# Self-attention: a second buffer for the transposed probabilities in the last batch items, with the waits around it and the GpSimd order revised

A Trainium2 kernel in raw Bass, reviewed for correctness before it was run.

## The reference

~~~python
import numpy as np
import jax
import jax.numpy as jnp
def _softmax(x, axis=-1):
    return jax.nn.softmax(x, axis=axis)
def _gelu(x):
    return jax.nn.gelu(x, approximate=True)
def _silu(x):
    return jax.nn.silu(x)
def _sigmoid(x):
    return jax.nn.sigmoid(x)
def _layernorm(x, axis=-1, eps=1e-05):
    m = jnp.mean(x, axis=axis, keepdims=True)
    v = jnp.var(x, axis=axis, keepdims=True)
    return (x - m) / jnp.sqrt(v + eps)
def _scatter_add(tgt, idx, src, axis=0):
    return tgt.at[idx].add(src)
def _segment_sum(src, seg, n):
    return jax.ops.segment_sum(src, seg, n)
kernel_name = 'mk_decoder_postln_d1_seqx_r2_d645f7'
def setup_inputs(seed: int=0):
    np.random.seed(seed)
    _w = jnp.asarray
    def _rec_inputs():
        import jax
        import jax.numpy as jnp
        _rk = jax.random.key(seed)
        x = -0.003407 + 1.001 * jax.random.normal(jax.random.fold_in(_rk, 1), (32, 100, 512), jnp.float32)
        _lenS = 100 - jax.random.randint(jax.random.fold_in(_rk, 7), (32,), 0, max(1, 100 // 4) + 1, jnp.int32)
        _lenS2 = 722 - jax.random.randint(jax.random.fold_in(_rk, 8), (32,), 0, max(1, 722 // 4) + 1, jnp.int32)
        _ctx_1024P = jax.random.normal(jax.random.fold_in(_rk, 11), (32, 16, 512), jnp.float32)
        _ctx_1024c = jax.random.dirichlet(jax.random.fold_in(_rk, 511), 0.3 * jnp.ones((16,), jnp.float32), (32, 722))
        _ctx_1024t = jnp.einsum('bsk,bkd->bsd', _ctx_1024c, _ctx_1024P)
        _ctx_1024t = _ctx_1024t * jax.lax.rsqrt(jnp.mean(jnp.square(_ctx_1024t)) + 1e-12) * 0.953939
        ctx_1024 = -5.72187e-05 + 0.999849 * (_ctx_1024t + 0.3 * jax.random.normal(jax.random.fold_in(_rk, 611), (32, 722, 512), jnp.float32))
        return (x, ctx_1024)
    x, ctx_1024 = _rec_inputs()
    def _L0_attn_setup():
        import jax, jax.numpy as jnp
        import numpy as np
        B, N, D_IN, D_OUT, H = (2, 1024, 512, 512, 16)
        HEAD_DIM = D_OUT // H
        key = jax.random.key(seed)
        ks = jax.random.split(key, 8)
        s = 0.02
        return {'x': jax.random.normal(ks[0], (B, N, D_IN), dtype=jnp.float32), 'Wq': jax.random.normal(ks[1], (D_IN, D_OUT), dtype=jnp.float32) * s, 'Wk': jax.random.normal(ks[2], (D_IN, D_OUT), dtype=jnp.float32) * s, 'Wv': jax.random.normal(ks[3], (D_IN, D_OUT), dtype=jnp.float32) * s, 'Wo': jax.random.normal(ks[4], (D_OUT, D_OUT), dtype=jnp.float32) * s, 'bo': jnp.zeros((D_OUT,), dtype=jnp.float32), 'w': jax.random.uniform(ks[5], (H,), dtype=jnp.float32), 'v': jax.random.uniform(ks[6], (H,), dtype=jnp.float32)}
    _L0_attn_all = _L0_attn_setup()
    _L0_attn_in = {k: v for k, v in _L0_attn_all.items() if k in ('Wq', 'Wk', 'Wv', 'Wo', 'bo', 'w', 'v')}
    del _L0_attn_all
    def _L0_xattn_setup():
        import jax, jax.numpy as jnp
        import numpy as np
        import math
        HIDDEN = 512
        HEADS = 16
        HEAD_DIM = HIDDEN // HEADS
        B, LQ, LK = (8, 16, 4096)
        key = jax.random.key(seed)
        ks = jax.random.split(key, 8)
        s = 1.0 / math.sqrt(HIDDEN)
        return {'query': jax.random.normal(ks[0], (B, LQ, HIDDEN), jnp.float32), 'key': jax.random.normal(ks[1], (B, LK, HIDDEN), jnp.float32), 'value': jax.random.normal(ks[2], (B, LK, HIDDEN), jnp.float32), 'Wq': jax.random.normal(ks[3], (HIDDEN, HIDDEN), jnp.float32) * s, 'bq': jnp.zeros((HIDDEN,), jnp.float32), 'Wk': jax.random.normal(ks[4], (HIDDEN, HIDDEN), jnp.float32) * s, 'bk': jnp.zeros((HIDDEN,), jnp.float32), 'Wv': jax.random.normal(ks[5], (HIDDEN, HIDDEN), jnp.float32) * s, 'bv': jnp.zeros((HIDDEN,), jnp.float32), 'Wo': jax.random.normal(ks[6], (HIDDEN, HIDDEN), jnp.float32) * s, 'bo': jnp.zeros((HIDDEN,), jnp.float32)}
    _L0_xattn_all = _L0_xattn_setup()
    _L0_xattn_in = {k: v for k, v in _L0_xattn_all.items() if k in ('Wq', 'bq', 'Wk', 'bk', 'Wv', 'bv', 'Wo', 'bo')}
    del _L0_xattn_all
    def _L0_ffn_setup():
        import jax, jax.numpy as jnp
        import numpy as np
        DIM = 512
        HIDDEN = 1536
        SCALE = 1.0 / 127.0
        def _dequant(w_int, dtype):
            return w_int.astype(dtype) * jnp.asarray(SCALE, dtype)
        key = jax.random.key(seed)
        k_x, k_g, k_u, k_d = jax.random.split(key, 4)
        x = jax.random.normal(k_x, (4, 1024, DIM), dtype=jnp.float32)
        w_gate = jax.random.randint(k_g, (HIDDEN, DIM), -127, 128, dtype=jnp.int32)
        w_up = jax.random.randint(k_u, (HIDDEN, DIM), -127, 128, dtype=jnp.int32)
        w_down = jax.random.randint(k_d, (DIM, HIDDEN), -127, 128, dtype=jnp.int32)
        return {'x': x, 'w_gate': w_gate, 'w_up': w_up, 'w_down': w_down}
    _L0_ffn_all = _L0_ffn_setup()
    _L0_ffn_in = {k: v for k, v in _L0_ffn_all.items() if k in ('w_gate', 'w_up', 'w_down')}
    del _L0_ffn_all
    return {'x': x, 'ctx_1024': ctx_1024, 'L0_attn_Wq': _L0_attn_in['Wq'], 'L0_attn_Wk': _L0_attn_in['Wk'], 'L0_attn_Wv': _L0_attn_in['Wv'], 'L0_attn_Wo': _L0_attn_in['Wo'], 'L0_attn_bo': _L0_attn_in['bo'], 'L0_attn_w': _L0_attn_in['w'], 'L0_attn_v': _L0_attn_in['v'], 'L0_xattn_Wq': _L0_xattn_in['Wq'], 'L0_xattn_bq': _L0_xattn_in['bq'], 'L0_xattn_Wk': _L0_xattn_in['Wk'], 'L0_xattn_bk': _L0_xattn_in['bk'], 'L0_xattn_Wv': _L0_xattn_in['Wv'], 'L0_xattn_bv': _L0_xattn_in['bv'], 'L0_xattn_Wo': _L0_xattn_in['Wo'], 'L0_xattn_bo': _L0_xattn_in['bo'], 'L0_ffn_w_gate': _L0_ffn_in['w_gate'], 'L0_ffn_w_up': _L0_ffn_in['w_up'], 'L0_ffn_w_down': _L0_ffn_in['w_down']}
def reference(x, ctx_1024, L0_attn_Wq, L0_attn_Wk, L0_attn_Wv, L0_attn_Wo, L0_attn_bo, L0_attn_w, L0_attn_v, L0_xattn_Wq, L0_xattn_bq, L0_xattn_Wk, L0_xattn_bk, L0_xattn_Wv, L0_xattn_bv, L0_xattn_Wo, L0_xattn_bo, L0_ffn_w_gate, L0_ffn_w_up, L0_ffn_w_down):
    import jax
    import jax.numpy as jnp
    def _L0_attn_ref(x, Wq, Wk, Wv, Wo, bo, w, v):
        import jax, jax.numpy as jnp
        import numpy as np
        B, N, D_IN, D_OUT, H = (2, 1024, 512, 512, 16)
        HEAD_DIM = D_OUT // H
        b, n, _ = x.shape
        h = w.shape[0]
        hd = Wq.shape[1] // h
        def proj(W):
            return (x @ W).reshape(b, n, h, hd).transpose(0, 2, 1, 3)
        q, k, val = (proj(Wq), proj(Wk), proj(Wv))
        pos = jnp.arange(n)
        R = jnp.abs(pos[:, None] - pos[None, :]).astype(x.dtype)
        wv = w[:, None, None]
        vv = v[:, None, None]
        R_hat = (1.0 + jnp.exp(vv)) / (1.0 + jnp.exp(vv - wv * R))
        scores = jax.nn.relu(jnp.einsum('bhqd,bhkd->bhqk', q, k)) * R_hat[None]
        causal = jnp.triu(jnp.ones((n, n), dtype=bool), k=1)
        scores = jnp.where(causal[None, None], -jnp.inf, scores)
        attn = jax.nn.softmax(scores / np.sqrt(hd).astype(x.dtype), axis=-1)
        ctx = jnp.einsum('bhqk,bhkd->bhqd', attn, val)
        ctx = ctx.transpose(0, 2, 1, 3).reshape(b, n, h * hd)
        return ctx @ Wo + bo
    def _L0_xattn_ref(query, key, value, Wq, bq, Wk, bk, Wv, bv, Wo, bo):
        import jax, jax.numpy as jnp
        import numpy as np
        import math
        HIDDEN = 512
        HEADS = 16
        HEAD_DIM = HIDDEN // HEADS
        B, LQ, LK = (8, 16, 4096)
        b, lq, _ = query.shape
        lk = key.shape[1]
        q = (query @ Wq.T + bq).reshape(b, lq, HEADS, HEAD_DIM)
        k = (key @ Wk.T + bk).reshape(b, lk, HEADS, HEAD_DIM)
        v = (value @ Wv.T + bv).reshape(b, lk, HEADS, HEAD_DIM)
        scale = 1.0 / math.sqrt(HEAD_DIM)
        scores = jnp.einsum('bqhd,bkhd->bhqk', q * scale, k)
        probs = jax.nn.softmax(scores, axis=-1)
        attn = jnp.einsum('bhqk,bkhd->bqhd', probs, v).reshape(b, lq, HIDDEN)
        return attn @ Wo.T + bo
    def _L0_ffn_ref(x, w_gate, w_up, w_down):
        import jax, jax.numpy as jnp
        import numpy as np
        DIM = 512
        HIDDEN = 1536
        SCALE = 1.0 / 127.0
        def _dequant(w_int, dtype):
            return w_int.astype(dtype) * jnp.asarray(SCALE, dtype)
        wg = _dequant(w_gate, x.dtype)
        wu = _dequant(w_up, x.dtype)
        wd = _dequant(w_down, x.dtype)
        gate = jnp.einsum('bsd,hd->bsh', x, wg)
        up = jnp.einsum('bsd,hd->bsh', x, wu)
        h = jax.nn.silu(gate) * up
        return jnp.einsum('bsh,dh->bsd', h, wd)
    x = _layernorm(x + _L0_attn_ref(x, L0_attn_Wq, L0_attn_Wk, L0_attn_Wv, L0_attn_Wo, L0_attn_bo, L0_attn_w, L0_attn_v), axis=-1)
    x = _layernorm(x + _L0_xattn_ref(x, ctx_1024, ctx_1024, L0_xattn_Wq, L0_xattn_bq, L0_xattn_Wk, L0_xattn_bk, L0_xattn_Wv, L0_xattn_bv, L0_xattn_Wo, L0_xattn_bo), axis=-1)
    x = _layernorm(x + _L0_ffn_ref(x, L0_ffn_w_gate, L0_ffn_w_up, L0_ffn_w_down), axis=-1)
    return x
_drawn_inputs = setup_inputs
def setup_inputs(seed=0):
    import zlib
    import numpy as np
    out = dict(_drawn_inputs(seed))
    spreads = {'L0_attn_bo': (0.0, 0.1),
     'L0_xattn_bq': (0.0, 0.309),
     'L0_xattn_bk': (0.0, 0.8),
     'L0_xattn_bv': (0.0, 0.1),
     'L0_xattn_bo': (0.0, 0.1)}
    factors = {'L0_attn_Wq': 3.077, 'L0_attn_Wk': 3.061, 'L0_attn_w': 8.0, 'L0_attn_v': 8.0}
    for name, (base, spread) in spreads.items():
        noise = np.random.default_rng([zlib.crc32(name.encode()), seed]).standard_normal(out[name].shape)
        drawn = base * np.exp(spread * noise) if base else spread * noise
        out[name] = jnp.asarray(drawn.astype(out[name].dtype))
    for name, factor in factors.items():
        out[name] = (out[name] * factor).astype(out[name].dtype)
    return out
~~~

## The kernel before

This version passed the check below.

Parts that the change does not touch are left out, as marked.

~~~python
from contextlib import ExitStack
import math
import concourse.bass as bass
from concourse import mybir
B, T, S, D, H = 32, 100, 722, 512, 16
HD = D // H
F = 1536
P = 128
KD = D // P
KF = F // P
N = B * T
GT = 640
NG = N // GT
TT = GT // P
HALF = GT // 2
HALF_P = P // 2
QUADS = H // 4
QT = 4 * T
EPS = 1e-5
FSCALE = 1.0 / 127.0
ISQ = float(HD) ** -0.5
EXACT = 4096.0
MASK = 2.0 ** 100
FLOOR = 2.0 ** -90
FAR = -3.0e38
# ... lines 26 to 28 left out
ALU = mybir.AluOpType
ACT = mybir.ActivationFunctionType
AX = mybir.AxisListType
def wait(eng, sem, value):
    if isinstance(value, int) and value <= 0:
        return
    eng.wait_ge(sem, value)
# ... lines 36 to 42 left out
def products(pe, out, terms, chunks, lhs, rhs):
    last = None
    for k in range(chunks):
        for n, (a, b) in enumerate(terms):
            last = pe.matmul(out, lhs(a, k), rhs(b, k),
                             start=(k == 0 and n == 0), stop=(k == chunks - 1 and n == len(terms) - 1))
    return last
SPLIT = ((0, 0), (0, 1), (1, 0))
# ... lines 51 to 76 left out
    return load, high, low
def phase_self_attention(nc, sem, passed, xT, wq, wk, wv, w, v, v_d, o_d, x, bo, bq, x1_d, cq_d, raws, cross_w,
                         w_gate, w_up, w_down, biggest, ctxT):
    next_w = raws[0:2]
    HALVES = 2 * KD
    UNITS = 2 * HALVES + TT
    TOTAL = NG * UNITS
    BEFORE = 11
    V_RING = 3
    V_UNIT = (8, 9, 18, 19, 20)
    RING = 3
    EXTRA = 80
    HH = H // 2
    BLOCKS = P // 32
    MOVES = BLOCKS * (BLOCKS - 1) // 2
    QU = KD * 2
    TURN_AFTER = {0: 0, 2: 1, 3: 2, 5: 3, 6: 4}
    LAST_UNITS = 28
    with ExitStack() as ctx, ExitStack() as of_attention, ExitStack() as of_units, ExitStack() as of_outputs:
        def sb(name, shape, dt=F32):
            return of_attention.enter_context(nc.sbuf_tensor("A_" + name, shape, dt))
        def right(held, name, shape, dt=F32):
            return held.enter_context(nc.sbuf_tensor(name, shape, dt, side="right"))
        def unit_sb(name, shape, dt=F32):
            return right(of_units, "A_" + name, shape, dt)
        def out_sb(name, shape, dt=F32):
            return right(of_outputs, "C_" + name, shape, dt)
        def psum(name):
            return ctx.enter_context(nc.psum_tensor("A_" + name, [P, 512], F32))
        staging = [right(ctx, f"wstage{i}", [P, KD, D]) for i in range(2)]
        ident = cross_w("ident", [P, P], F32)
        minus_half = cross_w("minus_half", [P, 1], F32)
        largest = cross_w("biggest1", [P, 1], F32), cross_w("biggest_all", [P, 1], F32), cross_w("inexact", [P, 1], I32)
        W = [Split(unit_sb, n, [P, KD, D]) for n in ("wq", "wk", "wv")]
        wv_raw = unit_sb("wv_raw", [P, KD, D])
        xraw = unit_sb("xraw", [P, KD, GT])
        xs = [Split(unit_sb, f"x{i}", [P, KD, GT]) for i in range(2)]
        v_out = [staging[1][:, i, :] for i in range(V_RING)]
        of_units.close()
        wb, vb, ev = (sb(n, [T, H]) for n in ("wb", "vb", "ev"))
        dist_i, dist = sb("dist_i", [T, T], I32), sb("dist", [T, T])
        rhat = sb("rhat", [T, H, T])
        vs = [sb(f"v{i}", [T, D]) for i in range(3)]
        e = [sb(f"e{i}", [P, H, P]) for i in range(2)]
        turned = sb("turned", [P, BLOCKS, H, 32])
        pT = [wv_raw[:, :, :].rearrange("p k n -> p (k n)").rearrange("p (a h r) -> p a h r", a=BLOCKS, r=32),
              sb("pT", [P, BLOCKS, H, 32])]
        neg_max = sb("neg_max", [T, 2, H])
        rowsum, inv = sb("rowsum", [T, 2, HH]), sb("inv", [T, 2, HH])
        oo = [sb(f"o{i}", [P, QUADS, T]) for i in range(2)]
        qk = [sb(n, [P, KD, RING * HALF + EXTRA]) for n in "qk"]
        ps_s = ctx.enter_context(nc.psum_tensor("A_ps_s", [P, 4, 512], F32))
        ps_t, ps_o = psum("ps_t"), psum("ps_o")
        ps_a = [psum(f"ps_a{i}") for i in range(2)]
        ps_u = [*ps_a, ps_t]
        first_loaded = [sem("A_first_loaded0"), sem("A_first_loaded1")]
        x_loaded, x_high, x_low = sem("A_x_loaded"), sem("A_x_high"), sem("A_x_low")
        first_high, first_low = sem("A_first_high"), sem("A_first_low")
        wq_loaded = [sem(f"A_wq_loaded{m}") for m in range(KD)]
        w_loaded = [None, *[sem(f"A_w_loaded{n}") for n in (1, 2)]]
        w_high, w_low, rows_loaded = sem("A_w_high"), sem("A_w_low"), sem("A_rows_loaded")
        next_loaded, consts = sem("A_next_loaded"), sem("A_consts")
        arg_done, arg_exp, rhat_step, rhat_done = (sem("A_" + n) for n in ("arg_done", "arg_exp", "rhat_step", "rhat_done"))
        unit_done, unit_out = sem("A_unit_done"), sem("A_unit_out")
        v_stored = [sem(f"A_v_stored{i}") for i in range(V_RING)]
        v_loaded = [sem(f"A_v_loaded{i}") for i in range(3)]
        s_done, rel_done, max_done = (sem("A_" + n) for n in ("s_done", "rel_done", "max_done"))
        exp_done, inv_done, norm_done = (sem("A_" + n) for n in ("exp_done", "inv_done", "norm_done"))
        turn_done, pv_done, o_done = (sem("A_" + n) for n in ("turn_done", "pv_done", "o_done"))
        moved, diag_done, cleared = sem("A_moved"), sem("A_diag_done"), sem("A_cleared")
        o_stored = [sem("A_o_stored0"), sem("A_o_stored1")]
        a_freed, b_freed = sem("A_freed"), sem("B_freed")
        ARGS = 2 + H
        def turned_x1(g):
            return os if g == NG - 1 else x1s
        def block_of(r):
            h = 0 if r < HALVES else 1
            r -= 0 if h == 0 else HALVES + 2
            return r // KD, r % KD, h
        def units_before(s):
            return min(TOTAL, BEFORE + -(-TOTAL * s // B))
        def slot(s, i):
            first, last = units_before(s), units_before(s + 1)
            return range(min(first + i, last), min(first + i + 1, last) if i < 3 else last)
        def in_ring(t):
            return t // HALF % RING * HALF + t % HALF
        def scored_before(n):
            return -(-(n - RING + 1) * HALF // T)
        def beyond(n):
            first = n * HALF // T * T
            return first + T - n * HALF if n % RING == 0 and 0 < first < n * HALF else 0
        def last_unit(b):
            g, r = divmod(b * T + T - 1, GT)
            return UNITS * g + (HALVES - 1 if r < HALF else 2 * HALVES + 1)
        assert units_before(LAST_UNITS) < units_before(LAST_UNITS + 1) == TOTAL
        for s in range(B):
            g, r = divmod(s * T + T - 1, GT)
            assert units_before(s) > last_unit(s)
            assert units_before(s + 1) > UNITS * g + V_UNIT[r // P]
        assert all(beyond(n) <= EXTRA for n in range(2 * NG))
        bo_b, bq_c = out_sb("bo_b", [P, D]), out_sb("bq_c", [P, KD])
        oraw, os = out_sb("oraw", [P, KD, GT]), Split(out_sb, "o", [P, KD, GT])
        xb = out_sb("xb", [P, TT, D])
# ... lines 180 to 191 left out
        cross = [Split(cross_w, n, [P, KD, D]) for n in ("cross_wk", "cross_wv")]
        ctx_at = nc.sbuf_base
        ctx0 = Split(lambda n, shape, dt: nc.alloc_sbuf_tensor_at(n, shape, dt, offset=ctx_at + (n[-3:] == "low") * 4 * KD * S),
                     "D_ctx0", [P, KD, S])
        ctx0_raw = [staging[k // 2][:, :, :].rearrange("p k n -> p (k n)")[:, k % 2 * S:(k % 2 + 1) * S] for k in range(KD)]
# ... lines 197 to 214 left out
        with nc.Block() as block:
# ... lines 216 to 218 left out
            def _(sp):
# ... lines 220 to 222 left out
                    sp.wait_ge(x_low, 1 + KD * (g - 1))
                    if g == 1:
                        sp.wait_ge(first_low, KD)
                    sp.dma_start(xraw[:, :, :], x_cols[:, :, col(g * GT, GT)]).then_inc(x_loaded, 16)
                def store_unit(u):
                    g, r = divmod(u, UNITS)
                    if r in V_UNIT:
                        n = TT * g + V_UNIT.index(r)
                        sp.wait_ge(unit_out, u + 1)
                        sp.dma_start(v_d[col(n * P, P), :], v_out[n % V_RING]).then_inc(v_stored[n % V_RING], 16)
                def load_v(b):
                    n = (b * T + T - 1) // P
                    wait(sp, pv_done, b - 2)
                    sp.wait_ge(v_stored[n % V_RING], 16 * (n // V_RING + 1))
                    sp.dma_start(vs[b % 3][:, :], v_d[col(b * T, T), :]).then_inc(v_loaded[b % 3], 16)
                def move(b):
                    sp.wait_ge(turn_done, 2 * (b + 1))
                    wait(sp, pv_done, b - 1)
                    if b == 0:
                        sp.wait_ge(cleared, 4)
                    for d in range(1, BLOCKS):
                        for a in range(d, BLOCKS):
                            j = a - d
                            sp.dma_start(pT[b % 2][32 * j:32 * (j + 1), a, :, :],
                                         turned[32 * a:32 * (a + 1), j, :, :]).then_inc(moved, 16)
                def store_o(b):
                    sp.wait_ge(o_done, b + 1)
                    sp.dma_start(o_tiled[:, :, col(b * T, T)], oo[b % 2][:, :, :]).then_inc(o_stored[b % 2], 16)
                def load_o(g):
                    wait(sp, o_low, TT * g)
                    sp.dma_start(oraw[:, :, :], o_d.rearrange("(k p) t -> p k t", p=P)[:, :, col(g * GT, GT)])\
                      .then_inc(o_loaded, 16)
                def load_x1(g):
                    wait(sp, r_done, TT * g)
                    sp.dma_start(xb[:, :, :], x[col(g * GT, GT), :].rearrange("(i p) n -> p i n", p=P))\
                      .then_inc(xb_loaded, 16)
                def store(g):
                    sp.wait_ge(x1_done, TT * (g + 1))
                    sp.dma_start(x1_d[col(g * GT, GT), :].rearrange("(i p) n -> p i n", p=P), x1[:, :, :])\
                      .then_inc(x1_stored, 16)
                def store_q(g):
                    for m in range(KD):
                        sp.wait_ge(qf_done, QU * g + 2 * (m + 1))
# ... lines 266 to 299 left out
                for s in range(B + 3):
# ... lines 301 to 311 left out
                    if s == LAST_UNITS + 1:
                        sp.wait_ge(unit_done, TOTAL)
                        for i in range(V_RING):
                            sp.wait_ge(v_stored[i], 16 * ((TT * NG - i + V_RING - 1) // V_RING))
# ... lines 316 to 359 left out
            def _(pool):
# ... lines 361 to 365 left out
                def split_x(g, k):
                    if k == 0:
                        wait(pool, unit_done, UNITS * (g - 1))
                        pool.wait_ge(x_loaded, 16 * g)
                    pool.tensor_copy(xs[g % 2][0][:, k, :], xraw[:, k, :]).then_inc(x_high, 1)
                    pool.wait_ge(x_high, 2 + KD * (g - 1) + k)
                    pool.tensor_tensor(xs[g % 2][1][:, k, :], xraw[:, k, :], xs[g % 2][0][:, k, :].bitcast(F32),
                                       ALU.subtract).then_inc(x_low, 1)
                def normalise(b, half):
                    pool.wait_ge(inv_done, 2 * b + half + 1)
                    part = e[b % 2][0:T, HH * half:HH * (half + 1), 0:T]
                    pool.tensor_tensor(part, part, inv[:, half, :].unsqueeze(2).broadcast_to([T, HH, T]), ALU.mult)\
                        .then_inc(norm_done, 1)
                def copy_diagonal(b, splits):
                    pool.wait_ge(turn_done, 2 * (b + 1))
                    wait(pool, pv_done, b - 1)
                    pool.wait_ge(norm_done, 2 * (b + 1))
                    pool.wait_ge(x_low, splits)
                    for a in range(BLOCKS):
                        rows = slice(32 * a, 32 * (a + 1))
                        pool.tensor_copy(pT[b % 2][rows, a, :, :], turned[rows, a, :, :]).then_inc(diag_done, 1)
                    pool.wait_ge(diag_done, BLOCKS * (b + 1))
                def add_bias(g, i):
                    if i == 0:
                        pool.wait_ge(xb_loaded, 16 * (g + TT))
                    pool.tensor_tensor(xb[:, i, :], xb[:, i, :], bo_b[:, :], ALU.add).then_inc(xb_done, 1)
                pool.memset(minus_half[:, :], -0.5).then_inc(consts, 1)
                for tile in e:
                    pool.memset(tile[:, :, :], 0.0).then_inc(cleared, 1)
                pool.memset(pT[1][:, :, :, :], 0.0).then_inc(cleared, 1)
                second = slice(HALF, GT)
                pool.wait_ge(first_loaded[1], 16)
                pool.wait_ge(w_low, KD)
                pool.tensor_copy(xs[0][0][:, :, second], xraw[:, :, second]).then_inc(x_high, 1)
                pool.wait_ge(x_high, 1)
                pool.tensor_tensor(xs[0][1][:, :, second], xraw[:, :, second], xs[0][0][:, :, second].bitcast(F32),
                                   ALU.subtract).then_inc(x_low, 1)
                for k in range(KD - 1):
                    split_x(1, k)
                pool.wait_ge(rhat_step, 2 * QUADS + 1)
                pool.affine_select(out=rhat[:, :, :], in_=rhat[:, :, :], compare_op=ALU.is_ge, fill=-MASK,
                                   base=0, pattern=[[0, H], [-1, T]], channel_multiplier=1).then_inc(rhat_done, 1)
                split_x(1, KD - 1)
                pool.memset(pT[0], 0.0).then_inc(cleared, 1)
                pool.wait_ge(cleared, 4)
                splits = 1 + KD
                for s in range(1, B + 2):
                    if s >= 2:
                        copy_diagonal(s - 2, splits)
                    if s <= B:
                        normalise(s - 1, 0)
                        normalise(s - 1, 1)
                    for g in range(2, NG):
                        if 0 <= s - (6 * g - 8) < KD:
                            split_x(g, s - (6 * g - 8))
                            splits += 1
                pool.wait_ge(b_loaded, 32)
                for g in range(NG):
                    add_bias(g, 0)
                    add_bias(g, 1)
                    for i in range(TT):
                        n = TT * g + i
                        pool.wait_ge(eps_done, n + 1)
                        wait(pool, x1_done, n - 1)
                        pool.tensor_tensor(rstd[n % 2][:, :], var_eps[n % 2][:, :], minus_half[:, :], ALU.pow)\
                            .then_inc(rstd_done, 1)
                        if i + 2 < TT:
                            add_bias(g, i + 2)
                for k in range(KD):
                    pool.wait_ge(ctx0_high, k + 1)
                    pool.tensor_tensor(ctx0[1][:, k, :], ctx0_raw[k], ctx0[0][:, k, :].bitcast(F32), ALU.subtract)\
# ... lines 437 to 439 left out
            def _(act):
# ... lines 441 to 456 left out
                def take_unit(u):
                    g, r = divmod(u, UNITS)
                    act.wait_ge(unit_done, u + 1)
                    if r in V_UNIT:
                        n = TT * g + V_UNIT.index(r)
# ... lines 462 to 464 left out
                    which, m, h = block_of(r)
                    half = 2 * g + h
                    wait(act, s_done, scored_before(half))
                    first = half % RING * HALF
                    if beyond(half):
                        act.activation(qk[which][:, m, RING * HALF:RING * HALF + beyond(half)],
                                       ps_u[u % 3][:, 0:beyond(half)], ACT.Copy)
                    act.activation(qk[which][:, m, first:first + HALF], ps_u[u % 3][:, 0:HALF], ACT.Copy).then_inc(unit_out, 1)
                def exps(b, half):
                    act.wait_ge(max_done, 2 * b + half + 1)
                    wait(act, inv_done, 2 * (b - 1) + half + 1)
                    for i in range(HH):
                        h = HH * half + i
                        head = e[b % 2][0:T, h, 0:T]
                        act.activation(head, head, ACT.Exp, bias=neg_max[:, b % 2, h:h + 1],
                                       accum_out=rowsum[:, half, i:i + 1]).then_inc(exp_done, 1)
                def take_result(b):
                    act.wait_ge(pv_done, b + 1)
# ... lines 483 to 512 left out
                for s in range(B + 3):
                    b, c = s - 3, s - 1
                    for i in range(4):
                        if 0 <= c < B and i < 2:
                            exps(c, i)
                        for u in slot(s, i):
                            take_unit(u)
                        if b >= 0 and i == 2:
                            take_result(b)
                    if s == B - 2:
# ... lines 523 to 549 left out
            def _(dve):
# ... lines 551 to 587 left out
                def scale(b):
                    dve.wait_ge(s_done, b + 1)
                    wait(dve, turn_done, 2 * (b - 1))
                    dve.scalar_tensor_tensor(
                        e[b % 2][0:T, :, 0:T].rearrange("p (a m) t -> p a m t", a=4),
                        ps_s[0:T, :, 0:QT].rearrange("p a (m t) -> p a m t", t=T), FLOOR,
                        rhat[:, :, :].rearrange("p (a m) t -> p a m t", a=4), ALU.max, ALU.mult).then_inc(rel_done, 1)
                def maximum(b, half):
                    heads = slice(HH * half, HH * (half + 1))
                    dve.wait_ge(rel_done, b + 1)
                    wait(dve, exp_done, H * (b - 2) + HH * (half + 1))
                    dve.tensor_reduce(neg_max[:, b % 2, heads], e[b % 2][0:T, heads, 0:T], AX.X, ALU.max, negate=True)\
                       .then_inc(max_done, 1)
                def invert_sums(b, half):
                    dve.wait_ge(exp_done, H * b + HH * (half + 1))
                    wait(dve, norm_done, 2 * (b - 1) + half + 1)
                    dve.reciprocal(inv[:, half, :], rowsum[:, half, :]).then_inc(inv_done, 1)
                def turn_blocks(b, half):
                    dve.wait_ge(norm_done, 2 * b + half + 1)
                    wait(dve, moved, 16 * MOVES * b)
                    wait(dve, diag_done, BLOCKS * b)
                    dve.transpose(turned[:, :, HH * half:HH * (half + 1), :].rearrange("p j h r -> p h j r"),
                                  e[b % 2][:, HH * half:HH * (half + 1), :].rearrange("p h (j r) -> p h j r", r=32))\
                       .then_inc(turn_done, 1)
                def low_o(g, i):
                    cols = slice(i * P, (i + 1) * P)
                    dve.wait_ge(o_high, TT * g + i + 1)
                    dve.wait_ge(o_loaded, 16 * (g + TT))
                    dve.tensor_tensor(os[1][:, :, cols], oraw[:, :, cols], os[0][:, :, cols].bitcast(F32),
                                      ALU.subtract).then_inc(o_low, 1)
                def normalise(n):
                    dve.wait_ge(rstd_done, n + 1)
                    if n == 0:
                        dve.wait_ge(pv_done, B - 1)
                    if n >= TT and n % TT == 0:
                        dve.wait_ge(x1_stored, 16 * (n // TT))
                    dve.tensor_scalar(x1[:, n % TT, :], r[n % 2][:, :], mv[n % 2][:, 0:1], rstd[n % 2][:, 0:1],
                                      ALU.subtract, ALU.mult).then_inc(x1_done, 1)
                def norm_tile(g, i):
                    n = TT * g + i
# ... lines 628 to 661 left out
                def scale_q(g):
                    for u in range(QU):
# ... lines 664 to 667 left out
                        dve.tensor_scalar(qo[:, u // 2, u % 2 * HALF:(u % 2 + 1) * HALF], ps_q[u % 4][:, 0:HALF],
                                          bq_c[:, u // 2:u // 2 + 1], ISQ, ALU.add, ALU.mult).then_inc(qf_done, 1)
                        if u in TURN_AFTER and g + 2 < NG:
                            low_o(g + 2, TURN_AFTER[u])
                        if u in TURN_AFTER and g + 2 == NG:
                            low_x1(NG - 1, TURN_AFTER[u])
                        if u in (1, 4, 7) and g < KD:
                            look_at_ints(g, u // 3)
                dve.wait_ge(first_loaded[0], 16)
# ... lines 677 to 689 left out
                for s in range(1, B + 2):
# ... lines 691 to 699 left out
                    if s == B + 1:
                        c_low(dve, [0], range(2, KD))
                    for half in range(2):
                        if c < B:
                            maximum(c, half)
                        if b >= 0:
                            turn_blocks(b, half)
                    if c < B:
                        invert_sums(c, 0)
# ... lines 709 to 724 left out
            def _(pe):
                def unit(u):
                    g, r = divmod(u, UNITS)
                    x, out = xs[g % 2], ps_u[u % 3]
                    wait(pe, unit_out, u - 2)
# ... lines 730 to 735 left out
                    if r in V_UNIT:
                        i = V_UNIT.index(r)
                        pe.wait_ge(w_low, 3 * KD)
                        products(pe, out[:, 0:D], SPLIT, KD,
                                 lambda a, k: x[a][:, k, i * P:(i + 1) * P],
                                 lambda a, k: W[2][a][:, k, :]).then_inc(unit_done, 1)
                        return
                    which, m, h = block_of(r)
                    pe.wait_ge(w_low, KD * which + m + 1 if which == 0 else 2 * KD)
                    products(pe, out[:, 0:HALF], SPLIT, KD,
                             lambda a, k: W[which][a][:, k, m * P:(m + 1) * P],
                             lambda a, k: x[a][:, k, h * HALF:(h + 1) * HALF]).then_inc(unit_done, 1)
                def scores(b):
                    pe.wait_ge(unit_out, last_unit(b) + 1)
# ... lines 750 to 757 left out
                def weighted_sum(b):
                    pe.wait_ge(v_loaded[b % 3], 16 * (b // 3 + 1))
                    wait(pe, o_done, b)
                    pe.wait_ge(moved, 16 * MOVES * (b + 1))
                    pe.wait_ge(diag_done, BLOCKS * (b + 1))
                    for bank in range(QUADS):
                        for m in range(4):
                            c = (4 * m + bank) * HD
                            last = pe.matmul(ps_o[HD * m:HD * (m + 1), bank * P:(bank + 1) * P], vs[b % 3][:, c:c + HD],
                                             pT[b % 2][0:T, :, 4 * bank + m, :], start=True, stop=True, tile_position=(0, HD * m))
                    last.then_inc(pv_done, 1)
                def project_o(g, i):
# ... lines 770 to 783 left out
                def project_q(g):
                    pe.wait_ge(tl_done, TT * (g + 1))
                    for u in range(QU):
                        n, m, h = QU * g + u, u // 2, u % 2
                        wait(pe, qf_done, n - 3)
                        products(pe, ps_q[u % 4][:, 0:HALF], SPLIT, KD,
                                 lambda a, k: norm_w[1][a][:, k, m * P:(m + 1) * P],
                                 lambda b, k: turned_x1(g)[b][:, k, h * HALF:(h + 1) * HALF]).then_inc(q_done, 1)
                        if u in TURN_AFTER and g + 2 == NG:
                            transpose_x1(NG - 1, TURN_AFTER[u])
                def between(s, i):
                    if s == B + 1 and i > 1:
                        if i == 2:
                            pe.wait_ge(w_low_c, KD)
# ... lines 798 to 805 left out
                for s in range(B + 2):
                    for i in range(4):
                        for u in slot(s, i):
                            unit(u)
                        if i == (0 if s > LAST_UNITS else 2) and s < B:
                            scores(s)
                        if s > LAST_UNITS:
                            between(s, i)
                        if i == 1 and s >= 3:
                            weighted_sum(s - 3)
                project_o(0, 2)
# ... lines 817 to 831 left out
def phase_cross_and_feed_forward(nc, sem, passed, ctxT, cq_d, held, bk, bv, o_d, x1_d, wo, bo, w_gate, w_up, w_down, biggest, out):
    ST = -(-S // P)
    LAST = S - (ST - 1) * P
    PARTS = 3
    PART = -(-S // PARTS)
    BANK_HALF = 256
    HALVES = ((0, 362), (362, S))
    PAIRS = H // 2
    KU = 2 * QUADS
    BLOCKS = P // 32
    QB = T // BLOCKS
    RUN = ST * 32
    FOURS = (B - 2) // 4
    FOURTH_V_STEP = (5, 7, 8, 9, 11)
    TAIL_STEP = (-2, 1, 2, 3, 6, 6, 9, 9)
    FULL = S - LAST
    THIRD = 32
    STEPS = PAIRS * B
    SUM_AFTER = 6
    V_STEP = (5, 6, 7, 9, 10, 11)
    QUERY_STEP = (2, 4, 6, 7)
    PIECE_STEP = (4, 5, 7, 8)
    FIRST = -6
    MAIN = STEPS - 4
    TAIL = MAIN // 2 - 3
    SLOTS = 4
    RESULT_AT = {1: QUADS * B - 2, 5: QUADS * B - 1}
    TURNED_FREE = {5: QUADS * B - 2, 16: QUADS * B - 1}
    FC = F // KD
    CONVERT_AT = {0: (2,), 1: (3,), 2: (4,), 9: (5,), 11: (6,), 13: (7,), 15: (8,), 17: (9,), 19: (10,), 21: (11,)}
    with ExitStack() as ctx:
        W, ident, minus_half, biggest1, biggest_all, inexact, ctx0, q_stored = held
        every_weight = 2 * 2 * KD * D * 4
        one_ctx = 2 * KD * S * 4
        low = nc.sbuf_base - every_weight
        class Region:
            def __init__(self, start, end):
                self.at, self.end = start, end
            def __call__(self, name, shape, dt=F32):
                held = nc.alloc_sbuf_tensor_at(name, shape, dt, offset=self.at)
                self.at += -(-4 * math.prod(shape[1:]) // 32) * 32
                assert self.at <= self.end
                return held
        rest_size = 104512
        rest_at = (nc.sbuf_usable_end - rest_size) // 32 * 32
        inputs = Region(nc.sbuf_base, rest_at)
        even_at, odd_at = inputs.at, inputs.at + one_ctx
        inputs.at = odd_at
# ... lines 880 to 887 left out
        qraw = rest("D_qraw", [P, QUADS, T])
        qs = rest("D_queries", [P, QUADS, BLOCKS, 32])
        vs = [rest("D_values0", [P, ST, D]), None]
        e = [rest(f"D_e{i}", [P, 2, ST * P]) for i in range(2)]
        turned = [rest(f"D_turned{i}", [P, BLOCKS, 4, RUN]) for i in range(2)]
        vs[1] = rest("D_values1", [P, ST, D])
        pT = [rest(f"D_pT{i}", [P, BLOCKS, 4, RUN]) for i in range(2)]
        oo = [rest(f"D_o{i}", [P, QUADS, T]) for i in range(2)]
        columns = rest("D_columns", [P, 5, 4])
# ... lines 897 to 913 left out
        EARLY = 5
        PIECES = 3 * KD
# ... lines 916 to 929 left out
        with ExitStack() as of_attention:
            ps_s = of_attention.enter_context(nc.psum_tensor("D_ps_s", [P, 4 * PARTS * BANK_HALF], F32))
        of_head = ps_s[:, :].rearrange("p (h a c) -> p h a c", h=4, a=PARTS)
        def psum(name):
            return ctx.enter_context(nc.psum_tensor(name, [P, 512], F32))
        ps_t = [psum(f"E_ps_t{i}") for i in range(2)]
        ps_g, ps_u = [psum(f"E_ps_g{i}") for i in range(2)], [psum(f"E_ps_u{i}") for i in range(2)]
        with ExitStack() as of_attention:
            ps_p = [of_attention.enter_context(nc.psum_tensor(f"D_ps_p{i}", [P, 512], F32)) for i in range(2)]
# ... lines 939 to 949 left out
        norm_done = [sem("D_norm_done0"), sem("D_norm_done1")]
        moved = [sem(f"D_moved{m}") for m in range(QUADS)]
        pv_done, o_done = sem("D_pv_done"), sem("D_o_done")
        stored = [sem("D_stored0"), sem("D_stored1")]
        def parts_of(n):
            return of_head[:, n % 4, :, 0:PART]
        def moved_count(quad):
            return 16 * BLOCKS * BLOCKS * (quad // QUADS + 1)
        def moved_sem(quad):
            return moved[quad % QUADS]
        def of_four(b):
            return (b - 2) // 4, (b - 2) % 4 if 2 <= b < 4 * FOURS + 2 else None
# ... lines 962 to 965 left out
        def values_taken(b, n=None):
            taken = sum(ST + shares(a) - is_fourth(a) for a in range(b))
            return taken + (0 if n is None else n + 1 + (shares(b) and n == ST - 1))
        unit_at, sum_at, piece_at, queries_at, tail_at = {}, {}, {}, {}, {}
        for q in range(FOURS):
# ... lines 971 to 994 left out
        def bank(*item):
            return ps_p[0] if item[0] == "o" and item[1] >= TAIL else ps_p[turn[item] % 2]
        def wait_bank(pe, *item):
            if item[0] == "o" and item[1] >= TAIL:
                pe.wait_ge(k_done, KU * B)
                pe.wait_ge(v_done, values_taken(B))
# ... lines 1001 to 1030 left out
        HU = 2 * KF
# ... lines 1032 to 1050 left out
        with nc.Block() as block:
            @block.sync
            def _(sp):
# ... lines 1054 to 1074 left out
                def move(quad):
                    sp.wait_ge(turn_done, 4 * quad + 4)
                    wait(sp, pv_done, quad - 1)
                    for d in range(1, BLOCKS):
                        for a in (0, 2, 1, 3):
                            j = (a + d) % BLOCKS
                            sp.dma_start(pT[quad % 2][32 * j:32 * (j + 1), a, :, :],
                                         turned[quad % 2][32 * a:32 * (a + 1), j, :, :]).then_inc(moved_sem(quad), 16)
                eo_rows = o_d.rearrange("(k p) t -> p k t", p=P)
                def load_o(g):
# ... lines 1085 to 1121 left out
                for b in range(B - 1):
# ... lines 1123 to 1131 left out
                    if b + 2 == B:
                        load_first_outputs()
                    if b % 4 == 3 and (b + 1) // 4 < FOURS:
                        load_tails((b + 1) // 4)
                    move(QUADS * b + 1)
# ... lines 1137 to 1162 left out
                def body(g, ahead=True):
                    for i in range(TT):
                        load_x1(g + 1, i)
                        if i == 0 and ahead:
                            load_o(g + 2)
                        store_out(g, i)
# ... lines 1169 to 1177 left out
            def _(pool):
# ... lines 1179 to 1183 left out
                def block_queries(b, m):
                    pool.wait_ge(q_loaded, 16 * (b + 1))
                    wait(pool, s_done, QUADS * (b - 1) + m + 1)
                    pool.tensor_copy(qs[:, m, :, 0:QB], qraw[:, m, :].rearrange("p (a q) -> p a q", a=BLOCKS))\
                        .then_inc(q_done, 1)
                def split_piece(b, k):
# ... lines 1190 to 1196 left out
                def split_tails(q, k, low):
                    if k == 0 and not low:
                        wait(pool, u_done, unit_count["v", 4 * q, ST - 1] if q else 0)
                        pool.wait_ge(t_loaded, 96 * (q + 1))
# ... lines 1201 to 1207 left out
                def add_bias(g, i):
                    if later(g):
                        pool.wait_ge(x1_loaded[i % 2], 16 * slot_count(g, i) + 16)
                    else:
                        pool.wait_ge(x1_loaded[i % 2], 16 * slot_count(1, i % 2))
                    rows = x1_rows(g, i)
                    pool.tensor_tensor(rows, rows, bo_b[:, :], ALU.add).then_inc(x1b_done, 1)
                def rstd_of(name, n):
                    pool.wait_ge(eps_done[name], n + 1)
# ... lines 1217 to 1283 left out
            def _(act):
# ... lines 1285 to 1290 left out
                def take_values(b, i):
                    rows = P if i < ST - 1 else LAST
                    act.wait_ge(u_done, unit_count["v", b, i])
                    if i == 0:
                        wait(act, pv_done, QUADS * (b - 1))
                    act.activation(vs[b % 2][0:rows, i, :], bank("v", b, i)[0:rows, 0:D], ACT.Copy).then_inc(v_done, 1)
                    if shares(b) and i == ST - 1:
                        q, j = of_four(b)
# ... lines 1299 to 1563 left out
            def _(pe):
# ... lines 1565 to 1645 left out
                def feed_forward(w, view):
# ... lines 1647 to 1667 left out
                    def down(g, i, out=ps_d):
# ... lines 1669 to 1676 left out
                        if out is ps_y:
                            pe.wait_ge(sum_done["a"], TT * NG)
                        wait(pe, sum_done["b"], n - (1 if isinstance(g, int) and g == NG - 1 and i else 0))
                        products(pe, out[:, :], ((0, 0), (1, 0)), KF,
                                 lambda a, k: view(hs[a][:, k, i * P:(i + 1) * P]),
# ... lines 1682 to 1721 left out
def build_decoder(nc, x, xT, ctxT, a_wq, a_wk, a_wv, a_wo, a_bo, a_w, a_v,
                  x_wq, x_bq, x_wk, x_bk, x_wv, x_bv, x_wo, x_bo, w_gate, w_up, w_down, out):
    with ExitStack() as ctx:
        def sem(name):
            return ctx.enter_context(nc.semaphore(name))
        def dram(name, shape):
            return nc.dram_tensor(name, shape, F32, kind="Internal").ap()
# ... lines 1729 to 1732 left out
        biggest = ctx.enter_context(nc.sbuf_tensor("biggest", [P, 3], F32))
        with ExitStack() as outer:
            def cross_w(name, shape, dt):
                return outer.enter_context(nc.sbuf_tensor(name, shape, dt))
# ... lines 1737 to 1740 left out
def kernel(x, ctx_1024, L0_attn_Wq, L0_attn_Wk, L0_attn_Wv, L0_attn_Wo, L0_attn_bo, L0_attn_w, L0_attn_v,
# ... lines 1742 to 1762 left out
    for name, a in given.items():
        arrays["in_" + name] = np.ascontiguousarray(a)
        args[name] = nc.dram_tensor("in_" + name, arrays["in_" + name].shape,
                                    mybir.dt.from_np(arrays["in_" + name].dtype), kind="ExternalInput").ap()
    args["out"] = nc.dram_tensor("out_0", [N, D], F32, kind="ExternalOutput").ap()
# ... lines 1768 to 1771 left out
~~~

## The change

From batch item `TWO_FROM` on, the block-transposed probabilities alternate between `turned` and a second buffer, `late_turned`. The VectorEngine then no longer waits for the previous item's block moves and diagonal copies before it transposes the next item. The second buffer takes SBUF above the attention tensors, where the activations of odd groups lay until their projection units finished. From the same point GpSimd normalises the next item before it copies the current item's diagonal blocks. The SP queue keeps only one item's moves in flight.

~~~diff
--- before.py
+++ after.py
@@ -91,8 +91,9 @@
     MOVES = BLOCKS * (BLOCKS - 1) // 2
     QU = KD * 2
     TURN_AFTER = {0: 0, 2: 1, 3: 2, 5: 3, 6: 4}
     LAST_UNITS = 28
+    TWO_FROM = 25
     with ExitStack() as ctx, ExitStack() as of_attention, ExitStack() as of_units, ExitStack() as of_outputs:
         def sb(name, shape, dt=F32):
             return of_attention.enter_context(nc.sbuf_tensor("A_" + name, shape, dt))
         def right(held, name, shape, dt=F32):
@@ -124,8 +125,9 @@
         neg_max = sb("neg_max", [T, 2, H])
         rowsum, inv = sb("rowsum", [T, 2, HH]), sb("inv", [T, 2, HH])
         oo = [sb(f"o{i}", [P, QUADS, T]) for i in range(2)]
         qk = [sb(n, [P, KD, RING * HALF + EXTRA]) for n in "qk"]
+        late_turned = nc.alloc_sbuf_tensor_at("A_late_turned", [P, BLOCKS, H, 32], F32, offset=nc.sbuf_base)
         ps_s = ctx.enter_context(nc.psum_tensor("A_ps_s", [P, 4, 512], F32))
         ps_t, ps_o = psum("ps_t"), psum("ps_o")
         ps_a = [psum(f"ps_a{i}") for i in range(2)]
         ps_u = [*ps_a, ps_t]
@@ -157,8 +159,12 @@
             return min(TOTAL, BEFORE + -(-TOTAL * s // B))
         def slot(s, i):
             first, last = units_before(s), units_before(s + 1)
             return range(min(first + i, last), min(first + i + 1, last) if i < 3 else last)
+        def own_turned(b):
+            return late_turned if b >= TWO_FROM and b % 2 else turned
+        def turned_last_by(b):
+            return b - 2 if b > TWO_FROM else b - 1
         def in_ring(t):
             return t // HALF % RING * HALF + t % HALF
         def scored_before(n):
             return -(-(n - RING + 1) * HALF // T)
@@ -237,15 +243,16 @@
                     sp.dma_start(vs[b % 3][:, :], v_d[col(b * T, T), :]).then_inc(v_loaded[b % 3], 16)
                 def move(b):
                     sp.wait_ge(turn_done, 2 * (b + 1))
                     wait(sp, pv_done, b - 1)
+                    wait(sp, moved, 16 * MOVES * b)
                     if b == 0:
                         sp.wait_ge(cleared, 4)
                     for d in range(1, BLOCKS):
                         for a in range(d, BLOCKS):
                             j = a - d
                             sp.dma_start(pT[b % 2][32 * j:32 * (j + 1), a, :, :],
-                                         turned[32 * a:32 * (a + 1), j, :, :]).then_inc(moved, 16)
+                                         own_turned(b)[32 * a:32 * (a + 1), j, :, :]).then_inc(moved, 16)
                 def store_o(b):
                     sp.wait_ge(o_done, b + 1)
                     sp.dma_start(o_tiled[:, :, col(b * T, T)], oo[b % 2][:, :, :]).then_inc(o_stored[b % 2], 16)
                 def load_o(g):
@@ -382,9 +389,9 @@
                     pool.wait_ge(norm_done, 2 * (b + 1))
                     pool.wait_ge(x_low, splits)
                     for a in range(BLOCKS):
                         rows = slice(32 * a, 32 * (a + 1))
-                        pool.tensor_copy(pT[b % 2][rows, a, :, :], turned[rows, a, :, :]).then_inc(diag_done, 1)
+                        pool.tensor_copy(pT[b % 2][rows, a, :, :], own_turned(b)[rows, a, :, :]).then_inc(diag_done, 1)
                     pool.wait_ge(diag_done, BLOCKS * (b + 1))
                 def add_bias(g, i):
                     if i == 0:
                         pool.wait_ge(xb_loaded, 16 * (g + TT))
@@ -409,13 +416,15 @@
                 pool.memset(pT[0], 0.0).then_inc(cleared, 1)
                 pool.wait_ge(cleared, 4)
                 splits = 1 + KD
                 for s in range(1, B + 2):
-                    if s >= 2:
+                    if 2 <= s < TWO_FROM + 2:
                         copy_diagonal(s - 2, splits)
                     if s <= B:
                         normalise(s - 1, 0)
                         normalise(s - 1, 1)
+                    if s >= TWO_FROM + 2:
+                        copy_diagonal(s - 2, splits)
                     for g in range(2, NG):
                         if 0 <= s - (6 * g - 8) < KD:
                             split_x(g, s - (6 * g - 8))
                             splits += 1
@@ -603,11 +612,13 @@
                     wait(dve, norm_done, 2 * (b - 1) + half + 1)
                     dve.reciprocal(inv[:, half, :], rowsum[:, half, :]).then_inc(inv_done, 1)
                 def turn_blocks(b, half):
                     dve.wait_ge(norm_done, 2 * b + half + 1)
-                    wait(dve, moved, 16 * MOVES * b)
-                    wait(dve, diag_done, BLOCKS * b)
-                    dve.transpose(turned[:, :, HH * half:HH * (half + 1), :].rearrange("p j h r -> p h j r"),
+                    wait(dve, moved, 16 * MOVES * (turned_last_by(b) + 1))
+                    wait(dve, diag_done, BLOCKS * (turned_last_by(b) + 1))
+                    if b == TWO_FROM:
+                        dve.wait_ge(unit_done, UNITS * (NG - 1))
+                    dve.transpose(own_turned(b)[:, :, HH * half:HH * (half + 1), :].rearrange("p j h r -> p h j r"),
                                   e[b % 2][:, HH * half:HH * (half + 1), :].rearrange("p h (j r) -> p h j r", r=32))\
                        .then_inc(turn_done, 1)
                 def low_o(g, i):
                     cols = slice(i * P, (i + 1) * P)
~~~

## The check

The check is the build for the chip, then a run in the instruction-level simulator with its race detector on. The run must end, and the outputs must be finite and agree with the reference within bounds. The ways it can end:

A. it passes
B. a data race: two accesses to the same memory (SBUF, PSUM or DRAM) that nothing orders, a PSUM bank conflict among them
C. a semaphore race: a wait that different increments can meet, or an increment or clear that is not ordered with a wait and can change what the wait sees
D. deadlock or hang: instructions wait on each other for ever, whether the build finds the cycle, the simulator stops, or the run times out
E. NaN or inf turns up in an output or on the way
F. wrong values: finite, but they differ from the reference by more than the check allows
G. a read of memory that was never written or still holds another tile's data, or an access out of bounds
H. the build refuses the kernel: no space, an operand or instruction that the hardware rules do not allow, or a check of the builder such as low-precision accumulation
I. the chip stops the program with an error

## The review, before the run

**Buffer rotation.** `own_turned(b)` gives `late_turned` to 25, 27, 29 and 31, and `turned` to every other item. For b = 26 the previous user of `turned` is 24, and `turned_last_by(26)` is 24. For b = 27 the previous user of `late_turned` is 25, which also matches. For b = 25 the helper returns 24, stricter than needed. For b = 0 the count is 0 and `wait` skips it. The writer, the SP moves and the Pool copies all go through `own_turned(b)`.

**Counts on `moved`.** MOVES is 6, so each item adds 96. For b > 25 the VectorEngine waits for 96·(b−1) while item b−1's moves may be in flight. The Trainium skill's DMA page warns that two DMAs sharing a semaphore can fill each other's count. The added `wait(sp, moved, 16 * MOVES * b)` closes this: move(b−1) is not issued until `moved` is 96·(b−1). Only items up to b−2 can therefore satisfy the VectorEngine's wait. PE's wait for 96·(b+1) is covered the same way by move(b+1).

**Counts on `diag_done`.** Each item adds 4, all from Pool, and Pool waits on them itself. The VectorEngine asks for 4·(b−1), which is item b−2. PE still asks for 4·(b+1).

**Pool order and deadlock.** The branches `2 <= s < 27` and `s >= 27` copy each item once: 24 at s = 26, 25 at s = 27, 31 at s = 33.
- At s = 27 `normalise(26, 0)` needs `inv_done` from DVE step 27 and `normalise(26, 1)` needs it from DVE step 28; both come after `turn_blocks(25)`. That needs the copies and moves of 24 and `normalise(25)`, already issued, and the units of groups 0 to 3.
- `turn_blocks(27)` at step 29 needs diagonal 25, which follows `normalise(26)`; nothing loops back.
- At the end, `weighted_sum(30)` on PE needs `copy_diagonal(30)`, behind `normalise(31)`. That depends on ACT's `exps(31)`, placed before `take_result(29)`. There is no cycle.
- The last copy waits for `norm_done` 64, so every normalise is still covered.

**`pT`.** Both writers still wait for `pv_done` at b−1. Moves and diagonal copies touch different blocks. PE waits for both.

**Uninitialised reads.** The two halves of `turn_blocks` write all 16 heads of `late_turned` on 128 partitions. The padding rows of `e` were cleared. Shape and dtype match `turned`.

**Placement of `late_turned`.** This place deserves the least trust. The visible left allocations end near 83.7 KB. The right-side staging and unit tensors take 124,928 bytes. With 208 KiB usable, the lowest of them, part of `xs[1]`, starts near 88 KB. The 8 KiB buffer covers a small gap and part of `xs[1]`.

Group 3 is the last to use `xs[1]`. `dve.wait_ge(unit_done, UNITS * (NG - 1))` waits for 84, which is every unit of groups 0 to 3. Pool's writes to `xs[1]` precede those units through `x_low`. `units_before(22)` is already 84, so the wait cannot stall a cycle.

The other tenants are the `of_outputs` tensors, allocated downward from the right after `of_units.close()`. `alloc_sbuf_tensor_at` leaves `nc.sbuf_base` alone, as the later `low = nc.sbuf_base - every_weight` shows. The allocator therefore does not keep these tensors off the new buffer.

Adding up the likely sizes (`bo_b`, `oraw`, `os`, `xb`, residual tiles, `x1`, `x1s`, `norm_w`), the lowest could reach about 86 KB, inside the buffer.
- If that tensor is `x1s` or `qo`, it is written after transposes or projections that should follow `weighted_sum(31)`. That sum waits for item 31's moves and copies, so the order holds.
- If it is the low half of `norm_w[1]`, its write must also follow those reads. The lines that decide this are not shown.

The explicit `unit_done` wait shows that the aliasing was considered.

**Numerics.** The same values flow through the same instructions.

Chances: A 0.70, B 0.18, C 0.03, D 0.03, E 0.01, F 0.02, G 0.01, H 0.02, I 0.00.

Forecast: A.

## The result

The version failed with a data race.

~~~text
RaceCondition: Serialization hazard (Pool instruction with Q7 core 2 reading SBUF partitions 32-47 then Pool instruction with Q7 core 0 reading SBUF partitions 32-47): the earlier instruction is Pool instruction #202 and engine Pool is only synchronized with Pool instructions through #200 when the current instruction issues; two Q7 cores both reading, or both writing, the same 16 SBUF partitions at the same time can corrupt data and hang the Pool engine (seen on trn2 hardware). Make the Pool engine wait for the earlier instruction's completion before it issues the current one.
Earlier instruction:
I-1100 :  PL TensorTensor wait:S[A_inv_done]>=54 out=[dt.float32@A_e0_set+1024:[[2048, 100], [128, 8], [1, 100]]] in=[dt.float32@A_e0_set+1024:[[2048, 100], [128, 8], [1, 100]], dt.float32@A_inv_set+8:[[16, 100], [1, 8], [0, 100]]] op=AluOpType.mult  update:S[A_norm_done]++1
Current instruction:
I-1106 :  PL TensorCopy out=[dt.float32@A_pT_set+66048:[[2048, 32], [1, 512]]] in=[dt.float32@A_late_turned_49_set+66048:[[2048, 32], [1, 512]]]  update:S[A_diag_done]++1
~~~

## The repair

A later version passed the same check. Against the failing version:

~~~diff
--- before.py
+++ after.py
@@ -380,19 +380,19 @@
                                        ALU.subtract).then_inc(x_low, 1)
                 def normalise(b, half):
                     pool.wait_ge(inv_done, 2 * b + half + 1)
                     part = e[b % 2][0:T, HH * half:HH * (half + 1), 0:T]
                     pool.tensor_tensor(part, part, inv[:, half, :].unsqueeze(2).broadcast_to([T, HH, T]), ALU.mult)\
                         .then_inc(norm_done, 1)
                 def copy_diagonal(b, splits):
                     pool.wait_ge(turn_done, 2 * (b + 1))
                     wait(pool, pv_done, b - 1)
-                    pool.wait_ge(norm_done, 2 * (b + 1))
+                    pool.wait_ge(norm_done, min(2 * (b + 1 + (b >= TWO_FROM)), 2 * B))
                     pool.wait_ge(x_low, splits)
                     for a in range(BLOCKS):
                         rows = slice(32 * a, 32 * (a + 1))
                         pool.tensor_copy(pT[b % 2][rows, a, :, :], own_turned(b)[rows, a, :, :]).then_inc(diag_done, 1)
                     pool.wait_ge(diag_done, BLOCKS * (b + 1))
                 def add_bias(g, i):
                     if i == 0:
                         pool.wait_ge(xb_loaded, 16 * (g + TT))
                     pool.tensor_tensor(xb[:, i, :], xb[:, i, :], bo_b[:, :], ALU.add).then_inc(xb_done, 1)
~~~

## Why

**The fault.** From `TWO_FROM` on, the change runs GpSimd's `copy_diagonal(s - 2, splits)` after the two `normalise(s - 1, …)` calls. The wait inside `copy_diagonal` kept its old count, `pool.wait_ge(norm_done, 2 * (b + 1))`.

In the old order, the newest normalise before `copy_diagonal(b)` was that of item b, which raises `norm_done` to 2(b+1). The wait therefore drained Pool's latest normalise. In the new order, for items 25 to 30, `normalise(b + 1, 0)` and `normalise(b + 1, 1)` have also been issued, and `norm_done` ends at 2(b+2). The wait is two increments short.

**Matching the message.**
- The earlier instruction waits for `A_inv_done` ≥ 54. `normalise` waits for 2b + half + 1, so it is `normalise(26, 1)`. Its operand `A_e0_set` agrees with b % 2 = 0.
- The current instruction writes `A_pT_set+66048`. Since 66048 = 32·2048 + 512, this is partitions 32 to 63, block a = 1, of `pT[1]`. Its input is `late_turned`, so it belongs to an odd item from 25 on.
- At s = 27, the first trip of the new order, Pool issues `normalise(26, 0)`, `normalise(26, 1)` and then `copy_diagonal(25)`. That copy waits only for `norm_done` 52, which `normalise(25, 1)` supplies.
- “Through #200” with the earlier instruction at #202 fits this: the two normalises of item 26 lie after the last synchronised instruction. Lines left out prevent an absolute count of the numbers.

The two instructions share no bytes: one works in `e[0]` and `inv`, the other in `late_turned` and `pT[1]`. The hazard is two Q7 cores on the same 16 partitions. The normalise starts at partition 0, and the message has its core 2 reading 32–47. The copy starts at partition 32, and the message has its core 0 reading the same partitions. This suggests that cores are dealt out from an instruction's start partition. It would also explain why the a = 0 copy, which starts at partition 0, was not the one reported.

**The repair.** The count becomes `min(2 * (b + 1 + (b >= TWO_FROM)), 2 * B)`.
- For b = 25 it is 54, and for b = 30 it is 64. Each equals all the normalise increments issued by then, so the wait cannot pass before the last normalise completes.
- For b = 31 no further normalise exists, and `min` holds the count at 64.
- For b ≤ 24 nothing changes.

This is a cure: Pool now waits for the completion that the message asks for. The awaited instructions are already ahead in Pool's own program, so the wait adds no cycle.

**What has no part in it.** `late_turned`, `own_turned`, `turned_last_by`, the SP wait on `moved`, and the VectorEngine's waits on `moved`, `diag_done` and `unit_done` are unchanged in the passing version. The branch split that moved the call is also unchanged; only the count that it made stale was corrected.

**Not settled.** No run shows how much time the new order gains, or whether outputs would have been wrong with the short count.

## On a chip

The tool message says that two Q7 cores both reading or both writing the same 16 partitions at the same time can corrupt data and hang the Pool engine, and that this was seen on trn2 hardware. The Trainium skill's page "GPSIMD Engine Reference" supports part of this: consecutive Pool instructions are no barrier between cores. This kernel was not run on a chip, so harm is possible but not shown for it.

## The review in hindsight

The step that went wrong is “The last copy waits for `norm_done` 64, so every normalise is still covered.” Only item 31 was counted there. For items 25 to 30 the wait asks for 52 to 62, while the normalises already issued raise the semaphore to 54 to 64. Of items 25 to 31, the single covered one is item 31, which has no later item's normalise in front of its copy.

The Pool section asked whether each item is copied once and whether the new order could deadlock. On what orders one Pool instruction behind another it has only the sentence quoted, which checks the final count.

The code held a clue. In `copy_diagonal` the `norm_done` wait is redundant for data: `turn_done` ≥ 2(b+1) already implies it, because `turn_blocks` itself waits for `norm_done`. A wait by Pool on Pool's own semaphore, beside the similar ones on `x_low` and `diag_done`, points to a drain of Pool. Comparing its count with the new issue order at s = 27 gives 52 against 54.

The exact core numbering in the message could not be read from the code. The broken drain could.

B received 0.18, but the doubt that the review voiced was about the placement of `late_turned`, which the passing version leaves as it was.

## What to carry to other kernels

When instructions are reordered on GpSimd, recompute every wait that the engine makes on its own semaphores: these counts, another wait or a drain must cover every earlier instruction that can read the same partitions through another Q7 core when the later one reads them, or write them when the later one writes them. Sharing no bytes is not enough, since the checker treats two cores reading the same 16 partitions as a hazard when nothing has made Pool wait for the earlier instruction's completion. A same-engine wait that looks redundant for data may be a drain. Check its count on the first trip of the new order, not only on the last.
